# A change to a kernel

A Trainium2 kernel in Tile. Each change is traced through the code before it is run; then its result is given, and at the end why.

## The inputs

From the reference program:

~~~python
kernel_name = 'mk_adj_resnorm_d4_adj_256_372c4f'
~~~

The reference program's inputs, by name, type and shape:

~~~text
x: float32 [4096, 256]
adj: int32 [4096, 4096]
L0_gnn_positions: float32 [4096, 3]
L0_gnn_curv_feats: float32 [4096, 6]
L0_gnn_W: float32 [256, 256]
L0_gnn_a_l: float32 [8, 32]
L0_gnn_a_r: float32 [8, 32]
L0_gnn_Wc: float32 [8, 6]
L0_gnn_gate: float32 []
L1_gnn_W_fc: float32 [256, 256]
L1_gnn_b_fc: float32 [256]
L1_gnn_w_att: float32 [512]
L1_gnn_b_att: float32 []
L2_gnn_W: float32 [4, 256, 64]
L2_gnn_a1: float32 [4, 64]
L2_gnn_a2: float32 [4, 64]
L2_gnn_Wr: float32 [256, 256]
L2_gnn_br: float32 [256]
L2_gnn_gamma: float32 [256]
L2_gnn_beta: float32 [256]
L3_gnn_W0: float32 [256, 256]
L3_gnn_W1: float32 [256, 256]
L3_gnn_a1: float32 [512, 1]
L3_gnn_W2: float32 [256, 256]
L3_gnn_a2: float32 [512, 1]
L3_gnn_W3: float32 [256, 256]
L3_gnn_a3: float32 [512, 1]
~~~

## The kernel

This version passes the check below. Parts that the changes do not touch are left out, as marked.

~~~python
from contextlib import ExitStack
import concourse.bass as bass
import concourse.tile as tile
from concourse import mybir
from concourse._compat import with_exitstack
from concourse.masks import make_identity
F32 = mybir.dt.float32
F32R = mybir.dt.float32r
BF16 = mybir.dt.bfloat16
U8 = mybir.dt.uint8
I32 = mybir.dt.int32
AF = mybir.ActivationFunctionType
ALU = mybir.AluOpType
AX = mybir.AxisListType
PSUM = bass.MemoryType.PSUM
DRAM = bass.MemoryType.DRAM
P = 128
IC = 512
C = 256
EPS = 1e-5
NOT_EDGE = -1e30
SLOT_TILES = [29, 21, 18, 17, 15, 15, 14, 13, 13, 12, 12, 11, 11, 11, 10, 10,
              10, 10, 10, 9, 9, 9, 9, 9, 9, 9, 8, 8, 8, 8, 8, 8]
@with_exitstack
def gnn_stack(ctx: ExitStack, tc: tile.TileContext, a: dict, out: bass.AP):
    nc = tc.nc
    N = out.shape[0]
    NT = N // P
    NIC = N // IC
    ITS = IC // P
    ctx.enter_context(nc.allow_non_contiguous_dma(reason="small parameters and replicated rows"))
    const = ctx.enter_context(tc.tile_pool(name="const", bufs=1))
    carry = ctx.enter_context(tc.tile_pool(name="carry", bufs=2))
    epi = ctx.enter_context(tc.tile_pool(name="epi", bufs=2))
    dram = ctx.enter_context(tc.tile_pool(name="dram", bufs=1, space=DRAM))
    ident = const.tile([P, P], F32, name="ident")
    make_identity(nc, ident)
    ones = const.tile([P, P], F32, name="ones")
    nc.vector.memset(ones, 1.0)
    eps = const.tile([P, 1], F32, name="eps")
    nc.vector.memset(eps, EPS)
    mask_d = dram.tile([NIC, P, NT, IC], U8, name="mask_d")
    def tags(pool, names):
        count = [0]
        def ps(shape, name):
            count[0] += 1
            return pool.tile(shape, F32, name=name, tag=names[count[0] % len(names)])
        return ps
    class Projection:
        def __init__(self, name, nh, scores, nf, w, wt, V=None, f1=None, bias=None, pre=None, extra=None):
            self.name, self.nh, self.nf, self.V, self.f1, self.bias, self.extra = name, nh, nf, V, f1, bias, extra
            self.w, self.wt, self.scores, self.pre = w, wt, scores, pre
            self.f2 = carry.tile([P, NT, nh], F32, name=f"{name}_f2", tag="f2")
            self.xs = carry.tile([P, 2, NT], F32, name=f"{name}_xs", tag="xs")
            self.cs = carry.tile([P, nh, C // nh + 1], F32, name=f"{name}_cs", tag="cs")
        def prepare(self, st, ps):
            self.ps = ps
            nh, nf = self.nh, self.nf
            wp = st.enter_context(tc.tile_pool(name=f"{self.name}_w", bufs=1))
            self.xp = st.enter_context(tc.tile_pool(name=f"{self.name}_x", bufs=2))
            wx = wp.tile([P, 2, C + nf], F32, name="wx")
            nc.gpsimd.dma_start(wx[:, :, 0:C], self.w.rearrange("(k p) o -> p k o", p=P))
            wt = wp.tile([P, 2, C], F32, name="wt")
            nc.gpsimd.dma_start(wt, self.wt.rearrange("(k p) o -> p k o", p=P))
            amat = wp.tile([P, 2, nf], F32, name="amat")
# ... lines 66 to 73 left out
            if self.pre is not None:
                pre = wp.tile([P, 2, C], F32, name="pre")
                nc.gpsimd.dma_start(pre, self.pre.rearrange("(k p) o -> p k o", p=P))
                both = wp.tile([P, 2, C + nf], F32, name="both")
# ... lines 78 to 84 left out
            if self.bias is not None:
                self.bx = wp.tile([P, C + nh], F32, name="bx")
                nc.gpsimd.dma_start(self.bx[:, 0:C], self.bias.partition_broadcast(P))
                bcol = wp.tile([P, 2, 1], F32, name="bcol")
                nc.gpsimd.dma_start(bcol, self.bias.rearrange("(k p o) -> p k o", p=P, o=1))
                wide = wp.tile([P, 2, P], F32, name="bwide")
# ... lines 91 to 95 left out
            if self.extra is not None:
                self.wr = wp.tile([P, 2, C], F32, name="wr")
                nc.gpsimd.dma_start(self.wr, self.extra[0].rearrange("(k p) o -> p k o", p=P))
        def rows(self, T, x):
            nh, ps = self.nh, self.ps
            pt = ps([P, 2, P], "xT_p")
            xT = self.xp.tile([P, 2, P], F32, name="xT")
# ... lines 103 to 126 left out
        def sums(self):
            nh = self.nh
            total = self.xp.tile([P, 2, 1], F32, name="total")
            nc.vector.tensor_reduce(total, self.xs, AX.X, ALU.add)
            wide = self.xp.tile([P, 2, P], F32, name="total_w", bufs=1)
            nc.vector.tensor_copy(wide, total.to_broadcast([P, 2, P]))
            pc = self.ps([P, C], "pc")
            for kt in range(2):
                nc.tensor.matmul(pc, wide[:, kt, :], self.wx[:, kt, 0:C], start=kt == 0, stop=kt == 1)
            nc.vector.memset(self.cs, float(N))
            pc_h, D = pc.rearrange("p (h d) -> p h d", h=nh), C // nh
            if self.bias is None:
                nc.vector.tensor_copy(self.cs[:, :, 0:D], pc_h)
            else:
                nc.vector.scalar_tensor_tensor(self.cs[:, :, 0:D], self.bx[:, 0:C].rearrange("p (h d) -> p h d", h=nh),
                                               float(N), pc_h, ALU.mult, ALU.add)
    def extremes(pool, ps, f2, nh, more=None):
        hl = pool.tile([P, 2 if more is None else 3, nh], F32, name="hl")
# ... lines 145 to 151 left out
        pt = ps([k, P], "spread_p")
        nc.tensor.transpose(pt, hl.rearrange("p a h -> p (a h)"), ident)
        best = pool.tile([k, 1], F32, name="spread_b")
        nc.vector.tensor_reduce(best, pt, AX.X, ALU.max)
        wide = pool.tile([k, P], F32, name="spread_w")
# ... lines 157 to 159 left out
        res = pool.tile([P, hl.shape[1], nh], F32, name="spread_r")
        nc.vector.tensor_copy(res.rearrange("p a h -> p (a h)"), pb)
        return hl, res
    def shifts(pool, high, neg_low, s, name):
        shape = list(high.shape)
        neg_M = pool.tile(shape, F32, name=f"{name}_neg_M")
        nc.vector.tensor_scalar_mul(neg_M, high, -1.0)
        v_shift = pool.tile(shape, F32, name=f"{name}_v_shift")
        nc.vector.tensor_scalar_mul(v_shift, high, -0.75)
        nc.vector.scalar_tensor_tensor(v_shift, neg_low, 0.25, v_shift, ALU.mult, ALU.add)
        sc = pool.tile(shape, F32, name=f"{name}_sc")
        nc.vector.tensor_sub(sc, high, neg_low)
        nc.vector.tensor_scalar_mul(sc, sc, 0.5 * s)
        return neg_M, v_shift, sc
    def row_factors(pool, ps, hl, fT, s, r_d, width, name):
        nh = fT.shape[0]
        ends = pool.tile([nh, 2], F32, name="ends")
        for k in range(2):
            pt = ps([nh, P], "ends_p")
            nc.tensor.transpose(pt, hl[:, k, :], ident)
            nc.vector.tensor_reduce(ends[:, k:k + 1], pt, AX.X, ALU.max)
        neg_M, _, sc = shifts(pool, ends[:, 0:1], ends[:, 1:2], s, name)
        for i in range(0, N, width):
            f = fT[:, i:i + width]
            nc.vector.tensor_scalar(f, f, neg_M, ends[:, 1:2], ALU.max, ALU.min)
            nc.scalar.activation(f, f, AF.Exp, bias=sc, scale=s)
            nc.sync.dma_start(r_d[:, i:i + width], f)
    def moments(y, mv):
        st = epi.tile([P, nc.vector.BN_STATS_DIM], F32, name="bn_st")
        nc.vector.bn_stats(st, y)
        nc.vector.bn_aggr(mv, st)
    def inv_std(mv, rs):
        nc.scalar.activation(rs, mv[:, :, 1], AF.Sqrt, bias=eps)
        nc.vector.reciprocal(rs, rs)
    def normed(dst, y, mv, rs):
        nc.vector.tensor_scalar(dst, y, mv[:, 0:1], rs, ALU.subtract, ALU.mult)
    def elu(o):
        neg = epi.tile([P, C], F32, name="elu_neg")
        nc.vector.tensor_scalar_min(neg, o, 0.0)
        nc.scalar.activation(neg, neg, AF.Exp)
        nc.vector.tensor_scalar_max(o, o, 0.0)
        nc.vector.scalar_tensor_tensor(o, neg, -1.0, o, ALU.add, ALU.add)
    def quotients(num, den, cs, nh, it):
        d = C // nh
        emp = epi.tile([P, 1], F32, name="emp")
        nc.vector.tensor_scalar(emp, den[:, 0, :], 0.0, None, ALU.is_equal)
        fixed = epi.tile([P, nh, d + 1], F32, name="fixed")
        nc.vector.scalar_tensor_tensor(fixed[:, :, 0:d], cs[:, :, 0:d], emp, num, ALU.mult, ALU.add)
        nc.vector.scalar_tensor_tensor(fixed[:, :, d:], cs[:, :, d:], emp, den, ALU.mult, ALU.add)
        rden = epi.tile([P, nh, 1], F32, name="rden")
        nc.vector.reciprocal(rden, fixed[:, :, d:])
        y = epi.tile([P, C], F32, name=f"y{it}", bufs=1)
        nc.vector.tensor_tensor(y.rearrange("p (h d) -> p h d", h=nh), fixed[:, :, 0:d],
                                rden.to_broadcast([P, nh, d]), ALU.mult)
        return y
    def residual_norm(ys, res, dst, i0):
        mv = epi.tile([P, len(ys), 2], F32, name="mv")
        for it, y in enumerate(ys):
            xr = epi.tile([P, C], F32, name="xr")
            nc.sync.dma_start(xr, res[i0 + it * P:i0 + (it + 1) * P, :])
            nc.gpsimd.tensor_add(y, y, xr)
            moments(y, mv[:, it, :])
        rs = epi.tile([P, len(ys)], F32, name="rs")
        inv_std(mv, rs)
        for it, y in enumerate(ys):
            normed(y, y, mv[:, it, :], rs[:, it:it + 1])
            nc.sync.dma_start(dst[i0 + it * P:i0 + (it + 1) * P, :], y)
    def f1_rows(proj, f_d):
        def sink(T, pf):
            f = proj.xp.tile([proj.nh, P], F32, name="f1")
            nc.vector.tensor_copy(f, pf)
            nc.sync.dma_start(f_d[:, T * P:(T + 1) * P], f)
        return sink
    def project_rows(proj, ys, i0):
        for it, y in enumerate(ys):
            proj.rows(i0 // P + it, y)
    H0, D0, CF = 8, 32, 6
    L = 16
    G = P // L
    KF = CF * L
    KD = KF + 1
    VW = H0 * (D0 + 1)
    TW = VW + H0 + KF
    NC = N // P
    BL = 4
    JR = 4
    ON_ACT = 3
    s1 = dram.tile([N, C], F32, name="s1")
    def layer0():
        lin = 1.0 - 0.2
        with ExitStack() as st:
            lp = st.enter_context(tc.tile_pool(name="l0", bufs=1))
            r_d = dram.tile([H0, N], F32, name="r0_d")
            table = dram.tile([N + 1, TW], F32, name="table0")
            cells = a["adjT"].rearrange("j (c i) -> (j c) i", i=P)
            ci = lp.tile([KD, 3, N // L], F32, name="ci")
            nc.vector.memset(ci[KF:KD], 0.0)
            cw = lp.tile([P, NT, H0], F32, name="cw")
            kw = lp.tile([KD, H0, L], F32, name="kw")
            with tc.tile_pool(name="l0_c", bufs=1) as cp, tc.tile_pool(name="l0_cps", bufs=1, space=PSUM) as cps:
                craw = cp.tile([P, N // L // P, KF], F32, name="craw")
                nc.sync.dma_start(craw, a["curv"].rearrange("(a g l) f -> g a (l f)", g=P, l=L))
                cj = cp.tile([CF, N], F32, name="cj")
                nc.sync.dma_start(cj, a["curvT"])
                for k in range(N // L // P):
                    pt = cps.tile([KF, P], F32, name="ci_p")
                    nc.tensor.transpose(pt, craw[:, k, :], ident)
                    nc.vector.tensor_copy(ci[0:KF, 0, k * P:(k + 1) * P], pt)
                nc.vector.tensor_scalar_mul(ci[0:KF, 1, :], ci[0:KF, 0, :], 0.5)
                nc.vector.tensor_scalar_mul(ci[0:KF, 2, :], ci[0:KF, 0, :], -1.0)
                wc = cp.tile([CF, H0], F32, name="wc")
                nc.gpsimd.dma_start(wc, a["L0_WcT"])
                gate = cp.tile([CF, 1], F32, name="gate")
                nc.gpsimd.dma_start(gate, a["L0_gate"][0].partition_broadcast(CF))
                nc.vector.tensor_scalar_mul(wc, wc, gate)
                rep = cp.tile([CF, L, CF], F32, name="rep")
                nc.vector.tensor_copy(rep, ident[0:CF, 0:CF].unsqueeze(1).to_broadcast([CF, L, CF]))
                pj = cps.tile([P, NT, H0], F32, name="cw_p")
                for T in range(NT):
                    nc.tensor.matmul(pj[:, T, :], cj[:, T * P:(T + 1) * P], wc, start=True, stop=True)
                nc.vector.tensor_copy(cw, pj)
                rng = cp.tile([CF, 2], F32, name="rng")
                nc.vector.tensor_reduce(rng[:, 0:1], cj, AX.X, ALU.max)
                nc.vector.tensor_reduce(rng[:, 1:2], cj, AX.X, ALU.min)
                nc.vector.tensor_scalar_mul(rng[:, 1:2], rng[:, 1:2], 0.5)
                nc.vector.tensor_sub(rng[:, 0:1], rng[:, 0:1], rng[:, 1:2])
                pw = cps.tile([KF, H0], F32, name="wc_p")
                nc.tensor.matmul(pw, rep.rearrange("p l f -> p (l f)"), wc, start=True, stop=True)
                wcol = cp.tile([KF, H0], F32, name="wcol")
                nc.vector.tensor_scalar_mul(wcol, pw, 2.0)
                delta = cp.tile([KF, L], F32, name="delta")
                nc.vector.tensor_reduce(delta, ident[0:KF, 0:KF].rearrange("p (l f) -> p l f", f=CF), AX.X, ALU.add)
                nc.vector.tensor_tensor(kw[0:KF], delta.unsqueeze(1).to_broadcast([KF, H0, L]),
                                        wcol.unsqueeze(2).to_broadcast([KF, H0, L]), ALU.mult)
                part = cp.tile([CF, 2, H0, 1], F32, name="wc_part")
                nc.vector.tensor_scalar(part[:, 0, :, 0], wc, 2.0, 0.0, ALU.mult, ALU.max)
                nc.vector.tensor_scalar(part[:, 1, :, 0], wc, 2.0, 0.0, ALU.mult, ALU.min)
                wide = cp.tile([CF, 2, H0, L], F32, name="wc_wide")
                nc.vector.tensor_copy(wide, part.to_broadcast([CF, 2, H0, L]))
                pc = cps.tile([1, H0 * L], F32, name="pc")
                for k in range(2):
                    nc.tensor.matmul(pc, rng[:, k:k + 1], wide[:, k].rearrange("p h l -> p (h l)"), start=k == 0, stop=k == 1)
                neg_pc = cp.tile([1, H0 * L], F32, name="neg_pc")
                nc.vector.tensor_scalar_mul(neg_pc, pc, -1.0)
                nc.sync.dma_start(kw[KF:KD].rearrange("p h l -> p (h l)"), neg_pc)
            kw_flat = kw.rearrange("p h l -> p (h l)")
            far = lp.tile([P, P], BF16, name="far")
            nc.vector.tensor_scalar_mul(far, ident, NOT_EDGE)
            ones_b = lp.tile([P, P], BF16, name="ones_b")
            nc.vector.memset(ones_b, 1.0)
            zeros = lp.tile([P, IC], BF16, name="zeros")
            nc.vector.memset(zeros, 0.0)
            upto = lp.tile([P, P], BF16, name="upto")
            nc.gpsimd.affine_select(upto, ones_b, pattern=[[1, P]], compare_op=ALU.is_ge, fill=0.0, base=0,
                                    channel_multiplier=-1)
            count_i = lp.tile([P, P], I32, name="count_i")
            nc.gpsimd.iota(count_i, pattern=[[1, P]], base=0, channel_multiplier=0)
            count = lp.tile([P, P], BF16, name="count")
            nc.vector.tensor_copy(count, count_i)
            tiles = lp.tile([P, NT], BF16, name="tiles")
            nc.vector.tensor_scalar_add(tiles, count[:, 0:NT], -float(NT))
            row_i = lp.tile([P, 1], I32, name="row_i")
            nc.gpsimd.iota(row_i, pattern=[[0, 1]], base=0, channel_multiplier=1)
            row = lp.tile([P, 1], F32, name="row")
            nc.vector.tensor_copy(row, row_i)
            go_on = lp.tile([P, BL, NT], F32, name="go_on")
            nc.vector.memset(go_on, 1.0)
            nc.vector.memset(go_on[:, :, 0:1], 0.0)
            sizes = lp.tile([P, NC], F32, name="sizes")
            adj_pool = st.enter_context(tc.tile_pool(name="l0_adj", bufs=2))
            lists = st.enter_context(tc.tile_pool(name="l0_list", bufs=2))
            pool = st.enter_context(tc.tile_pool(name="l0_ps", bufs=1, space=PSUM))
            ps = tags(pool, ["pa", "pb"])
            def edges(c):
                ai = adj_pool.tile([P, N], I32, name="ai")
                nc.sync.dma_start(ai, a["adj"][c * P:(c + 1) * P, :])
                ab = adj_pool.tile([P, N], BF16, name="ab")
                for k in range(2):
                    half = slice(k * N // 2, (k + 1) * N // 2)
                    nc.scalar.activation(ab[:, half], ai[:, half], AF.Relu)
                return ab
            def flags(f, k, ab):
                pf = ps([P, NT], "flags")
                for T in range(NT):
                    nc.tensor.matmul(pf[:, T:T + 1], ab[:, T * P:(T + 1) * P], ones_b[:, 0:1], start=True, stop=True)
                nc.vector.tensor_scalar(f[:, k, :], pf, 0.0, None, ALU.is_gt)
            def places(c0, f):
                flat = f.rearrange("p b t -> p (b t)")
                upto_p = ps([P, BL * NT], "upto_p")
                nc.tensor.matmul(upto_p, upto, flat, start=True, stop=True)
                total_p = ps([P, BL * NT], "total_p")
                nc.tensor.matmul(total_p, ones_b, flat, start=True, stop=True)
                x = lists.tile([P, BL * NT], F32, name="place")
                nc.vector.tensor_tensor_scan(x, go_on.rearrange("p b t -> p (b t)"), total_p, 0.0, ALU.mult, ALU.add)
                nc.vector.tensor_copy(sizes[:, c0:c0 + BL], x.rearrange("p (b t) -> p b t", b=BL)[:, :, NT - 1])
                nc.vector.tensor_sub(x, x, total_p)
                nc.vector.tensor_add(x, x, upto_p)
                nc.vector.tensor_mul(x, x, flat)
                xi = lists.tile([P, 3, BL * NT], I32, name="place_i")
                nc.vector.tensor_scalar_add(xi[:, 0], x, -1.0)
                nc.vector.tensor_single_scalar(xi[:, 1], xi[:, 0], 7, op=ALU.arith_shift_right)
                nc.vector.tensor_single_scalar(xi[:, 2], xi[:, 0], P - 1, op=ALU.bitwise_and)
                at = lists.tile([P, 2, BL, NT], BF16, name="place_b", bufs=3)
                nc.vector.tensor_copy(at.rearrange("p k b t -> p k (b t)"), xi[:, 1:])
                return at
            def listed(c, at, b):
                A = SLOT_TILES[c]
                here = lists.tile([P, NT, P], BF16, name="here")
                nc.vector.tensor_tensor(here, count.unsqueeze(1).to_broadcast([P, NT, P]),
                                        at[:, 1, b, :].unsqueeze(2).to_broadcast([P, NT, P]), ALU.is_equal)
                rhs = lists.tile([P, NT, 2, A], BF16, name="rhs")
                nc.vector.tensor_tensor(rhs[:, :, 1, :], count[:, 0:A].unsqueeze(1).to_broadcast([P, NT, A]),
                                        at[:, 0, b, :].unsqueeze(2).to_broadcast([P, NT, A]), ALU.is_equal)
                nc.vector.tensor_tensor(rhs[:, :, 0, :], rhs[:, :, 1, :], tiles.unsqueeze(2).to_broadcast([P, NT, A]),
                                        ALU.mult)
                nc.vector.tensor_scalar_mul(rhs[:, :, 1, :], rhs[:, :, 1, :], row)
                pl = ps([P, 2, A], "list_p")
                for T in range(NT):
                    nc.tensor.matmul(pl, here[:, T, :], rhs[:, T], start=T == 0, stop=T == NT - 1)
                x = lists.tile([P, 2, A], F32, name="list")
                nc.vector.tensor_copy(x, pl)
                nc.vector.scalar_tensor_tensor(x[:, 0], x[:, 0], float(P), x[:, 1], ALU.mult, ALU.add)
                idx = lists.tile([P, 2, A], I32, name="idx", bufs=BL + 2)
                nc.vector.tensor_scalar_add(idx[:, 0], x[:, 0], float(N))
                nc.vector.tensor_scalar(x[:, 1], x[:, 0], float(N), float(N - 1), ALU.add, ALU.min)
                nc.vector.tensor_scalar(idx[:, 1], x[:, 1], float(NC), float(c), ALU.mult, ALU.add)
                return idx
            fs = {}
            ats = {}
            idxs = {}
            def list_step(c):
                if c + 2 * BL < NC:
                    k, b = divmod(c + 2 * BL, BL)
                    if b == 0:
                        fs[k] = lists.tile([P, BL, NT], BF16, name="f")
                    flags(fs[k], b, edges(c + 2 * BL))
                    if b == BL - 1:
                        ats[k] = places(k * BL, fs.pop(k))
                if 0 <= c + BL < NC:
                    k, b = divmod(c + BL, BL)
                    idxs[c + BL] = listed(c + BL, ats[k], b)
            for c in range(-2 * BL, -BL):
                list_step(c)
            with ExitStack() as pr:
                pp = pr.enter_context(tc.tile_pool(name="l0_pro", bufs=1))
                xp = pr.enter_context(tc.tile_pool(name="l0_px", bufs=4))
                pps = pr.enter_context(tc.tile_pool(name="l0_pps", bufs=5, space=PSUM))
                def ps_p(shape, name):
                    return pps.tile(shape, F32, name=name, tag="p")
                V = pp.tile([P, NT, TW], F32, name="V0")
                by_head = V[:, :, 0:VW].rearrange("p t (h d) -> p t h d", h=H0)
                nc.vector.memset(by_head[:, :, :, D0:], 1.0)
                curv = pp.tile([P, NT, 1, CF], F32, name="curv")
                nc.sync.dma_start(curv[:, :, 0, :], a["curv"].rearrange("(t p) f -> p t f", p=P))
                nc.vector.tensor_copy(V[:, :, VW + H0:].rearrange("p t (l f) -> p t l f", f=CF),
                                      curv.to_broadcast([P, NT, L, CF]))
                none = pp.tile([1, TW], F32, name="none")
                nc.vector.memset(none, 0.0)
                nc.sync.dma_start(table[N:N + 1, :], none)
                scores = []
                for h in range(H0):
                    kt, p0 = divmod(h * D0, P)
                    scores.append((kt, p0, D0, h, a["L0_a_r"][h:h + 1, :].rearrange("o d -> d o")))
                    scores.append((kt, p0, D0, H0 + h, a["L0_a_l"][h:h + 1, :].rearrange("o d -> d o")))
                fT = pp.tile([H0, N], F32, name="fT0")
                proj = Projection("p0", H0, scores, 2 * H0, a["L0_Wio"], a["L0_Woi"],
                                  V=lambda T: by_head[:, T, :, 0:D0], f1=lambda T, pf: nc.vector.tensor_copy(fT[:, T * P:(T + 1) * P], pf))
                proj.prepare(pr, ps_p)
                for T in range(NT):
                    xt = xp.tile([P, C], F32, name="xt")
                    nc.sync.dma_start(xt, a["x"][T * P:(T + 1) * P, :])
                    proj.rows(T, xt)
                proj.sums()
                f2, csb = proj.f2, proj.cs
                with tc.tile_pool(name="l0_st", bufs=1) as sp:
                    g = sp.tile([P, NT, H0], F32, name="g0")
# ... lines 436 to 440 left out
                    v = sp.tile([P, NT, H0], F32, name="v0")
                    for h in range(H0):
                        nc.scalar.activation(v[:, :, h], g[:, :, h], AF.Exp, bias=v_shift[:, h:h + 1])
                        nc.scalar.activation(V[:, :, VW + h], f2[:, :, h], AF.Exp, bias=sc[:, h:h + 1], scale=-lin)
                    for T in range(NT):
                        nc.vector.tensor_tensor(by_head[:, T], by_head[:, T],
                                                v[:, T, :].unsqueeze(2).to_broadcast([P, H0, D0 + 1]), ALU.mult)
                        nc.sync.dma_start(table[T * P:(T + 1) * P, :], V[:, T, :])
                    row_factors(sp, ps_p, hl, fT, lin, r_d, N, "l0r")
            for c in range(-BL, 0):
                list_step(c)
            two = st.enter_context(tc.tile_pool(name="l0_two", bufs=2))
            three = st.enter_context(tc.tile_pool(name="l0_three", bufs=3))
            got = st.enter_context(tc.tile_pool(name="l0_got", bufs=10))
            ps_acc = st.enter_context(tc.tile_pool(name="l0_acc", bufs=2, space=PSUM))
            ps_s = st.enter_context(tc.tile_pool(name="l0_s", bufs=2, space=PSUM))
            def mask_bytes(k):
                j, ic = divmod(k, NIC)
                ai = two.tile([P, IC], I32, name="at")
                nc.sync.dma_start(ai, a["adjT"][j * P:(j + 1) * P, ic * IC:(ic + 1) * IC])
                mb = two.tile([P, IC], U8, name="mb")
                nc.vector.tensor_scalar(mb, ai, 0.0, None, ALU.is_gt)
                nc.sync.dma_start(mask_d[ic, :, j, :], mb)
            class Block:
                def __init__(self, c, t0, n, idx):
                    self.c, self.t0, self.n = c, t0, n
                    self.rows, self.far = [], []
                    for k in range(t0, t0 + n):
                        g = got.tile([P, TW], F32, name="g")
                        m = got.tile([P, P], I32, name="m")
                        if idx is None:
                            nc.sync.dma_start(g, table[k * P:(k + 1) * P, :])
                            nc.sync.dma_start(m, a["adjT"][k * P:(k + 1) * P, c * P:(c + 1) * P])
                        else:
                            nc.gpsimd.indirect_dma_start(g[:, :], None, table[:, :],
                                                         bass.IndirectOffsetOnAxis(ap=idx[:, 0, k:k + 1], axis=0))
                            nc.gpsimd.indirect_dma_start(m[:, :], None, cells,
                                                         bass.IndirectOffsetOnAxis(ap=idx[:, 1, k:k + 1], axis=0))
                        self.rows.append(g)
                        self.far.append(m)
                def differences(self):
                    n = self.n * P
                    pt = ps([KF, JR * P], "cj_p")
                    for k, g in enumerate(self.rows):
                        nc.tensor.transpose(pt[:, k * P:(k + 1) * P], g[:, VW + H0:], ident)
                    cj = two.tile([KD, JR * P], F32, name="cj")
                    nc.vector.memset(cj[KF:KD, :], 1.0)
                    nc.scalar.copy(cj[0:KF, 0:n], pt[:, 0:n])
                    self.d = two.tile([KD, G, JR * P], F32, name="d")
                    for g in range(G):
                        k = self.c * G + g
                        if g < G - ON_ACT:
                            nc.vector.tensor_scalar(self.d[:, g, 0:n], cj[:, 0:n], ci[:, 0, k:k + 1], ci[:, 1, k:k + 1],
                                                    ALU.max, ALU.subtract)
                        else:
                            nc.scalar.activation(self.d[:, g, 0:n], cj[:, 0:n], AF.Relu, bias=ci[:, 2, k:k + 1])
                def pair_terms(self, k):
                    ne = three.tile([P, P], BF16, name="ne")
                    nc.scalar.activation(ne, self.far[k], AF.Relu, bias=1.0, scale=-1.0)
                    by_group = ne.rearrange("p (g l) -> p g l", l=L)
                    s = ps_s.tile([P, G, H0, L], F32, name="s")
                    for q in range(0, G, 4):
                        nc.tensor.matmul(s[:, q:q + 4], far,
                                         by_group[:, q:q + 4].unsqueeze(2).to_broadcast([P, 4, H0, L]),
                                         start=True, stop=False)
                        for g in range(q, q + 4):
                            nc.tensor.matmul(s[:, g], self.d[:, g, k * P:(k + 1) * P], kw_flat, start=False, stop=g == q + 3)
                    e = three.tile([P, H0, P], F32, name="e")
                    nc.scalar.activation(e.rearrange("p h (g l) -> p g h l", l=L), s, AF.Exp)
                    return e
            def chunk(c, n, idx, after):
                R = two.tile([P, H0, P], F32, name="R0")
                nc.sync.dma_start(R, r_d[:, c * P:(c + 1) * P].partition_broadcast(P))
                acc = ps_acc.tile([P, H0 // 2, P], F32, name="acc0")
                nc.tensor.matmul(acc, zeros[0:1, 0:P], zeros[0:1, :], start=True, stop=False)
                for t0 in range(0, n, JR):
                    blk = Block(c, t0, min(JR, n - t0), idx)
                    blk.differences()
                    for k in range(blk.n):
                        e = blk.pair_terms(k)
                        g = blk.rows[k]
                        for h in range(H0):
                            nc.vector.scalar_tensor_tensor(e[:, h, :], R[:, h, :], g[:, VW + h:VW + h + 1], e[:, h, :],
                                                           ALU.max, ALU.mult)
                        for h in range(H0):
                            o = 64 * (h % 2)
                            nc.tensor.matmul(acc[o:o + D0 + 1, h // 2, :], g[:, h * (D0 + 1):(h + 1) * (D0 + 1)], e[:, h, :],
                                             start=False, stop=t0 + k == n - 1 and h >= H0 - 2)
                        after()
                sb = two.tile([97, H0 // 2, P], F32, name="sb0")
                nc.any.tensor_copy(sb, acc[0:97])
                pt = ps([P, H0 // 2, P], "sums0")
                for q in range(H0 // 2):
                    nc.tensor.transpose(pt[:, q, 0:97], sb[:, q, :], ident[0:97, 0:97])
                sums = pt.rearrange("p q (b d) -> p (q b) d", b=2)
                return quotients(sums[:, :, 0:D0], sums[:, :, D0:D0 + 1], csb, H0, c % ITS)
            todo = iter(range(NT * NIC))
            def convert():
                k = next(todo, None)
                if k is not None:
                    mask_bytes(k)
            ys = []
            for c in range(NC):
                list_step(c)
                ys.append(chunk(c, SLOT_TILES[c], idxs.pop(c), convert))
                if len(ys) == ITS:
                    residual_norm(ys, a["x"], s1, (c + 1 - ITS) * P)
                    ys = []
            for k in todo:
                mask_bytes(k)
            room = lp.tile([P, NC], F32, name="room")
            for c in range(NC):
                nc.vector.memset(room[:, c:c + 1], float(SLOT_TILES[c] * P))
            nc.vector.tensor_sub(sizes, sizes, room)
            worst = lp.tile([P, 1], F32, name="worst")
            nc.vector.tensor_reduce(worst, sizes, AX.X, ALU.max)
            over = lp.tile([P, 1], I32, name="over")
            nc.vector.tensor_scalar(over, worst, 0.0, None, ALU.is_gt)
            with tc.If(nc.values_load(over[0:1, 0:1], min_val=0, max_val=1) > 0):
                ys = []
                for c in range(NC):
                    ys.append(chunk(c, NT, None, lambda: None))
                    if len(ys) == ITS:
                        residual_norm(ys, a["x"], s1, (c + 1 - ITS) * P)
                        ys = []
    layer0()
    TG = 4
    def masks(pool, ic, nk, T):
        m = pool.tile([P, nk, TG, IC], U8, name="mask")
        for k in range(nk):
            nc.sync.dma_start(m[:, k], mask_d[ic + k, :, T:T + TG, :])
        return m
    def wide_accumulators(pool):
        return [pool.tile([P, C + 2], F32, name="acc", bufs=6) for _ in range(ITS)]
    def wide_quotients(acc, cs):
        return [quotients(t[:, 0:C].unsqueeze(1), t[:, C:C + 1].unsqueeze(1), cs, 1, it) for it, t in enumerate(acc)]
    def vector_scores(pairs):
        return [(kt, 0, P, col, vec[kt * P:(kt + 1) * P, :]) for col, vec in pairs for kt in range(2)]
    s2 = dram.tile([N, C], F32, name="s2")
    s3 = dram.tile([N, C], F32, name="s3")
    V1_d = dram.tile([NT, P, C], F32, name="V1_d")
    with ExitStack() as st:
        xp = st.enter_context(tc.tile_pool(name="l1_px", bufs=4))
        pool = st.enter_context(tc.tile_pool(name="l1_pps", bufs=1, space=PSUM))
        stage = {}
        def staged(T):
            stage[T] = xp.tile([P, 1, C], F32, name="staged")
            return stage[T]
        p1 = Projection("p1", 1, vector_scores([(0, a["L1_w_att"][C:].rearrange("(c o) -> c o", o=1))]), 1,
                        a["L1_Wio"], a["L1_Woi"], V=staged, bias=a["L1_b_fc"])
        p1.prepare(st, tags(pool, [f"p{k}" for k in range(6)]))
        for T in range(NT):
            xt = xp.tile([P, C], F32, name="xt")
            nc.sync.dma_start(xt, s1[T * P:(T + 1) * P, :])
            p1.rows(T, xt)
            nc.gpsimd.dma_start(V1_d[T], stage.pop(T)[:, 0, :])
        p1.sums()
    va = ctx.enter_context(tc.tile_pool(name="va", bufs=1))
    H2, D2 = 4, C // 4
    def layer1(proj, nxt):
        with ExitStack() as st:
            lp = st.enter_context(tc.tile_pool(name="l1", bufs=1))
            two = st.enter_context(tc.tile_pool(name="l1_two", bufs=2))
            work = st.enter_context(tc.tile_pool(name="l1_work", bufs=4))
            pool = st.enter_context(tc.tile_pool(name="l1_ps", bufs=1, space=PSUM))
# ... lines 606 to 608 left out
            v = lp.tile([P, NT], F32, name="v")
            nc.scalar.activation(v, proj.f2[:, :, 0], AF.Exp, bias=v_shift)
            Vp = lp.tile([P, NT, 2, C + 2], F32R, name="Vp")
            for T in range(NT):
                V = work.tile([P, C + 2], F32, name="V")
                nc.sync.dma_start(V[:, 0:C], V1_d[T])
                nc.vector.memset(V[:, C:], 1.0)
                nc.vector.tensor_scalar_mul(V, V, v[:, T:T + 1])
                nc.scalar.copy(Vp[:, T, 0, :], V)
                nc.vector.tensor_sub(Vp[:, T, 1, :], V, Vp[:, T, 0, :])
            for ic in range(NIC):
                acc = wide_accumulators(pool)
                for T in range(NT):
                    if T % TG == 0:
                        m = masks(work, ic, 1, T)
                    w = work.tile([P, IC], F32R, name="w")
                    nc.any.tensor_copy(w, m[:, 0, T % TG, :])
                    for it in range(ITS):
                        for k in range(2):
                            nc.tensor.matmul(acc[it], w[:, it * P:(it + 1) * P], Vp[:, T, k, :],
                                             start=T == 0 and k == 0, stop=T == NT - 1 and k == 1)
                if ic == 0:
                    nxt.prepare(st, ps)
                ys = wide_quotients(acc, proj.cs)
                residual_norm(ys, s1, s2, ic * IC)
                project_rows(nxt, ys, ic * IC)
            nxt.sums()
    vp = ctx.enter_context(tc.tile_pool(name="l2_vec", bufs=1))
    res_d = dram.tile([N, C], F32, name="l2_res")
    gamma = vp.tile([P, C], F32, name="gamma")
    nc.gpsimd.dma_start(gamma, a["L2_gamma"].partition_broadcast(P))
    beta = vp.tile([P, C], F32, name="beta")
    nc.gpsimd.dma_start(beta, a["L2_beta"].partition_broadcast(P))
    br = vp.tile([P, C], F32, name="br")
    nc.gpsimd.dma_start(br, a["L2_br"].partition_broadcast(P))
    def residual(T, pr):
        r = epi.tile([P, C], F32, name="xr")
        nc.vector.tensor_add(r, pr, br)
        nc.gpsimd.dma_start(res_d[T * P:(T + 1) * P, :], r)
    def layer2(proj, f_d, V, nxt):
        nk, s = 2, 1.0 - 0.2
        W = nk * IC
        with ExitStack() as st:
            lp = st.enter_context(tc.tile_pool(name="l2", bufs=1))
            two = st.enter_context(tc.tile_pool(name="l2_two", bufs=2))
            work = st.enter_context(tc.tile_pool(name="l2_work", bufs=3))
            pool = st.enter_context(tc.tile_pool(name="l2_ps", bufs=1, space=PSUM))
            ps = tags(pool, ["pa", "pb"])
            r_d = dram.tile([H2, N], F32, name="l2_r")
            hl, fs = extremes(lp, ps, proj.f2, H2)
            _, v_shift, sc = shifts(lp, fs[:, 0, :], fs[:, 1, :], s, "l2")
            with tc.tile_pool(name="l2_f", bufs=1) as fp:
                fT = fp.tile([H2, N], F32, name="fT2")
                nc.sync.dma_start(fT, f_d)
                row_factors(fp, ps, hl, fT, s, r_d, W, "l2r")
            v = lp.tile([P, NT, H2], F32, name="v")
            t_ = lp.tile([P, NT, H2], F32, name="t_")
# ... lines 666 to 668 left out
            for T in range(NT):
                nc.vector.tensor_tensor(V[:, T], V[:, T], v[:, T, :].unsqueeze(2).to_broadcast([P, H2, D2 + 1]),
                                        ALU.mult)
            num = [[pool.tile([P, IC], F32, name=f"num{q}{k}") for k in range(nk)] for q in range(H2 // 2)]
            den = [pool.tile([P, IC], F32, name=f"den{k}") for k in range(nk)]
            for k in range(nk):
                nc.vector.memset(den[k], 0.0)
            for ic in range(NIC // nk):
                i0 = ic * W
                R = two.tile([P, H2, nk, IC], F32, name="R")
                nc.sync.dma_start(R.rearrange("p h k i -> p h (k i)"), r_d[:, i0:i0 + W].partition_broadcast(P))
                for T in range(NT):
                    if T % TG == 0:
                        m = masks(work, ic * nk, nk, T)
                    ws = []
                    for h in range(H2):
                        w = work.tile([P, nk, IC], F32, name="w", bufs=8)
                        nc.vector.scalar_tensor_tensor(w, R[:, h], t_[:, T, h:h + 1], m[:, :, T % TG, :], ALU.max, ALU.mult)
                        ws.append(w)
                    edge = dict(start=T == 0, stop=T == NT - 1)
                    for q in range(H2 // 2):
                        for k in range(nk):
                            for e in range(2):
                                nc.tensor.matmul(num[q][k][e * D2:(e + 1) * D2, :], V[:, T, 2 * q + e, 0:D2],
                                                 ws[2 * q + e][:, k], **edge)
                    for k in range(nk):
# ... lines 695 to 699 left out
                for k in range(nk):
                    sb = lp.tile([P, H2 // 2 + 1, IC], F32, name=f"sb{k}")
# ... lines 702 to 704 left out
                for k in range(nk):
# ... lines 706 to 708 left out
                        pt = ps([P, H2 // 2 + 1, P], "pt")
# ... lines 710 to 713 left out
                    mv = epi.tile([P, ITS, 2], F32, name="mv")
                    for it, y in enumerate(ys):
                        elu(y)
                        r = epi.tile([P, C], F32, name="xr")
# ... lines 718 to 720 left out
                    rs = epi.tile([P, ITS], F32, name="rs")
# ... lines 722 to 729 left out
    def layer3(n, proj, f_d, V, nxt):
        s = 1.0 - 0.01
        with ExitStack() as st:
            lp = st.enter_context(tc.tile_pool(name=f"l3_{n}", bufs=1))
            two = st.enter_context(tc.tile_pool(name=f"l3_{n}_two", bufs=2))
            work = st.enter_context(tc.tile_pool(name=f"l3_{n}_work", bufs=4))
            pool = st.enter_context(tc.tile_pool(name=f"l3_{n}_ps", bufs=1, space=PSUM))
# ... lines 737 to 739 left out
            v = lp.tile([P, NT], F32, name="v")
            t_ = lp.tile([P, NT], F32, name="t_")
            nc.scalar.activation(v, proj.f2[:, :, 0], AF.Exp, bias=v_shift)
            nc.scalar.activation(t_, proj.f2[:, :, 0], AF.Exp, bias=sc, scale=-s)
            for ic in range(NIC):
                i0 = ic * IC
                R = two.tile([P, IC], F32, name="R")
# ... lines 747 to 750 left out
                for T in range(NT):
# ... lines 752 to 755 left out
                    w = work.tile([P, IC], F32, name="w")
# ... lines 757 to 776 left out
    V2 = va.tile([P, NT, H2, D2 + 1], F32, name="V2", tag="V")
    nc.vector.memset(V2[:, :, :, D2:], 1.0)
    f2_d = dram.tile([H2, N], F32, name="f2_d")
# ... lines 780 to 783 left out
    vb = ctx.enter_context(tc.tile_pool(name="vb", bufs=1))
    def third(n, pool):
        V = pool.tile([P, NT, C + 1], F32, name=f"V3_{n}", tag="V")
        nc.vector.memset(V[:, :, C:], 1.0)
        att = a[f"L3_a{n}"]
        proj = Projection(f"p3_{n}", 1, vector_scores([(0, att[C:]), (1, att[0:C])]), 2, a[f"L3_W{n}io"], a[f"L3_W{n}oi"],
                          V=lambda T: V[:, T, 0:C].unsqueeze(1), pre=a["L3_W0oi"] if n == 1 else None)
        f_d = dram.tile([1, N], F32, name=f"f3_{n}_d")
        proj.f1 = f1_rows(proj, f_d)
        return proj, V, f_d
# ... lines 794 to 799 left out
def kernel(**inputs):
# ... lines 801 to 837 left out
    aps = {
        k: nc.dram_tensor(f"in_{k}", v.shape, mybir.dt.from_np(v.dtype), kind="ExternalInput").ap()
        for k, v in arrays.items()
    }
    out = nc.dram_tensor("out", g["x"].shape, F32, kind="ExternalOutput").ap()
# ... lines 843 to 847 left out
~~~

## The check

Each version is built for the chip and then run in the instruction-level simulator with its race detector on. The run must end, and the outputs must be finite and agree with the reference within bounds. A version can fail by a data race, a semaphore race, a deadlock, NaN or inf, wrong values, a read of memory that it has not written, or a refusal by the build. The simulator fills memory that was never written with NaN and refuses most reads of bytes that still belong to an earlier tile. Tile gives a tile its slot at its first write; tiles of one tag take their slots in the order in which the code first writes them, while other ready work may be reordered; a deadlock over slots is found when the kernel is built.

## Change 1, to the kernel above

~~~diff
--- before.py
+++ after.py
@@ -393,13 +393,17 @@
                     if b == 0:
                         fs[k] = lists.tile([P, BL, NT], BF16, name="f")
                     flags(fs[k], b, edges(c + 2 * BL))
+                    yield
                     if b == BL - 1:
                         ats[k] = places(k * BL, fs.pop(k))
+                        yield
                 if 0 <= c + BL < NC:
                     k, b = divmod(c + BL, BL)
                     idxs[c + BL] = listed(c + BL, ats[k], b)
+                    yield
             for c in range(-2 * BL, -BL):
-                list_step(c)
+                for _ in list_step(c):
+                    pass
             with ExitStack() as pr:
                 pp = pr.enter_context(tc.tile_pool(name="l0_pro", bufs=1))
                 xp = pr.enter_context(tc.tile_pool(name="l0_px", bufs=4))
@@ -448,10 +452,11 @@
                         nc.sync.dma_start(table[T * P:(T + 1) * P, :], V[:, T, :])
                     row_factors(sp, ps_p, hl, fT, lin, r_d, N, "l0r")
             for c in range(-BL, 0):
-                list_step(c)
+                for _ in list_step(c):
+                    pass
             two = st.enter_context(tc.tile_pool(name="l0_two", bufs=2))
             three = st.enter_context(tc.tile_pool(name="l0_three", bufs=3))
-            got = st.enter_context(tc.tile_pool(name="l0_got", bufs=10))
+            got = st.enter_context(tc.tile_pool(name="l0_got", bufs=12))
             ps_acc = st.enter_context(tc.tile_pool(name="l0_acc", bufs=2, space=PSUM))
             ps_s = st.enter_context(tc.tile_pool(name="l0_s", bufs=2, space=PSUM))
             def mask_bytes(k):
@@ -483,17 +488,19 @@
                     pt = ps([KF, JR * P], "cj_p")
                     for k, g in enumerate(self.rows):
                         nc.tensor.transpose(pt[:, k * P:(k + 1) * P], g[:, VW + H0:], ident)
-                    cj = two.tile([KD, JR * P], F32, name="cj")
-                    nc.vector.memset(cj[KF:KD, :], 1.0)
+                    cj = cjs[self.turn]
                     nc.scalar.copy(cj[0:KF, 0:n], pt[:, 0:n])
                     self.d = two.tile([KD, G, JR * P], F32, name="d")
+                    yield
                     for g in range(G):
                         k = self.c * G + g
-                        if g < G - ON_ACT:
+                        if g % 3 < 2 and g < G - 1:
                             nc.vector.tensor_scalar(self.d[:, g, 0:n], cj[:, 0:n], ci[:, 0, k:k + 1], ci[:, 1, k:k + 1],
                                                     ALU.max, ALU.subtract)
                         else:
                             nc.scalar.activation(self.d[:, g, 0:n], cj[:, 0:n], AF.Relu, bias=ci[:, 2, k:k + 1])
+                        if g == G // 2 - 1:
+                            yield
                 def pair_terms(self, k):
                     ne = three.tile([P, P], BF16, name="ne")
                     nc.scalar.activation(ne, self.far[k], AF.Relu, bias=1.0, scale=-1.0)
@@ -508,46 +515,85 @@
                     e = three.tile([P, H0, P], F32, name="e")
                     nc.scalar.activation(e.rearrange("p h (g l) -> p g h l", l=L), s, AF.Exp)
                     return e
-            def chunk(c, n, idx, after):
-                R = two.tile([P, H0, P], F32, name="R0")
-                nc.sync.dma_start(R, r_d[:, c * P:(c + 1) * P].partition_broadcast(P))
-                acc = ps_acc.tile([P, H0 // 2, P], F32, name="acc0")
-                nc.tensor.matmul(acc, zeros[0:1, 0:P], zeros[0:1, :], start=True, stop=False)
-                for t0 in range(0, n, JR):
-                    blk = Block(c, t0, min(JR, n - t0), idx)
-                    blk.differences()
-                    for k in range(blk.n):
+            class Rows:
+                def __init__(self, c):
+                    self.R = two.tile([P, H0, P], F32, name="R0")
+                    nc.sync.dma_start(self.R, r_d[:, c * P:(c + 1) * P].partition_broadcast(P))
+                    self.acc = ps_acc.tile([P, H0 // 2, P], F32, name="acc0")
+                    nc.tensor.matmul(self.acc, zeros[0:1, 0:P], zeros[0:1, :], start=True, stop=False)
+                def weights(self, g, e):
+                    for h in range(H0):
+                        nc.vector.scalar_tensor_tensor(e[:, h, :], self.R[:, h, :], g[:, VW + h:VW + h + 1], e[:, h, :],
+                                                       ALU.max, ALU.mult)
+                def add(self, g, e, last):
+                    for h in range(H0):
+                        o = 64 * (h % 2)
+                        nc.tensor.matmul(self.acc[o:o + D0 + 1, h // 2, :], g[:, h * (D0 + 1):(h + 1) * (D0 + 1)], e[:, h, :],
+                                         start=False, stop=last and h >= H0 - 2)
+                def quotients(self, it):
+                    sb = two.tile([97, H0 // 2, P], F32, name="sb0")
+                    nc.any.tensor_copy(sb, self.acc[0:97])
+                    pt = ps([P, H0 // 2, P], "sums0")
+                    for q in range(H0 // 2):
+                        nc.tensor.transpose(pt[:, q, 0:97], sb[:, q, :], ident[0:97, 0:97])
+                    sums = pt.rearrange("p q (b d) -> p (q b) d", b=2)
+                    return quotients(sums[:, :, 0:D0], sums[:, :, D0:D0 + 1], csb, H0, it)
+            def attention(sizes_of, idx_of, beside):
+                plan = [(c, t0, min(JR, n - t0), n) for c, n in enumerate(sizes_of) for t0 in range(0, n, JR)]
+                blocks = {}
+                ys = []
+                due = []
+                def block(b):
+                    if b < len(plan) and b not in blocks:
+                        c, t0, n, _ = plan[b]
+                        blocks[b] = Block(c, t0, n, idx_of(c))
+                        blocks[b].turn = b % len(cjs)
+                        blocks[b].parts = blocks[b].differences()
+                def end(c, rows):
+                    ys.append(rows.quotients(c % ITS))
+                    if len(ys) == ITS:
+                        residual_norm(ys, a["x"], s1, (c + 1 - ITS) * P)
+                        ys.clear()
+                def sums(rows, g, e, last, c):
+                    rows.add(g, e, last)
+                    if last:
+                        end(c, rows)
+                rows = None
+                for b, (c, t0, n, size) in enumerate(plan):
+                    if t0 == 0:
+                        rows, work = Rows(c), beside(c)
+                    block(b)
+                    block(b + 1)
+                    blk = blocks.pop(b)
+                    for _ in blk.parts:
+                        pass
+                    for k in range(n):
                         e = blk.pair_terms(k)
-                        g = blk.rows[k]
-                        for h in range(H0):
-                            nc.vector.scalar_tensor_tensor(e[:, h, :], R[:, h, :], g[:, VW + h:VW + h + 1], e[:, h, :],
-                                                           ALU.max, ALU.mult)
-                        for h in range(H0):
-                            o = 64 * (h % 2)
-                            nc.tensor.matmul(acc[o:o + D0 + 1, h // 2, :], g[:, h * (D0 + 1):(h + 1) * (D0 + 1)], e[:, h, :],
-                                             start=False, stop=t0 + k == n - 1 and h >= H0 - 2)
-                        after()
-                sb = two.tile([97, H0 // 2, P], F32, name="sb0")
-                nc.any.tensor_copy(sb, acc[0:97])
-                pt = ps([P, H0 // 2, P], "sums0")
-                for q in range(H0 // 2):
-                    nc.tensor.transpose(pt[:, q, 0:97], sb[:, q, :], ident[0:97, 0:97])
-                sums = pt.rearrange("p q (b d) -> p (q b) d", b=2)
-                return quotients(sums[:, :, 0:D0], sums[:, :, D0:D0 + 1], csb, H0, c % ITS)
-            todo = iter(range(NT * NIC))
-            def convert():
-                k = next(todo, None)
-                if k is not None:
-                    mask_bytes(k)
-            ys = []
-            for c in range(NC):
-                list_step(c)
-                ys.append(chunk(c, SLOT_TILES[c], idxs.pop(c), convert))
-                if len(ys) == ITS:
-                    residual_norm(ys, a["x"], s1, (c + 1 - ITS) * P)
-                    ys = []
-            for k in todo:
-                mask_bytes(k)
+                        while due:
+                            sums(*due.pop())
+                        rows.weights(blk.rows[k], e)
+                        due.append((rows, blk.rows[k], e, t0 + k == size - 1, c))
+                        if b + 1 in blocks:
+                            next(blocks[b + 1].parts, None)
+                        next(work, None)
+                    if t0 + n == size:
+                        for _ in work:
+                            pass
+                while due:
+                    sums(*due.pop())
+            cjs = [lp.tile([KD, JR * P], F32, name=f"cj{k}") for k in range(2)]
+            for cj in cjs:
+                nc.vector.memset(cj[KF:KD, :], 1.0)
+            todo = list(range(NT * NIC))
+            def beside(c):
+                for _ in list_step(c):
+                    if todo:
+                        mask_bytes(todo.pop(0))
+                    yield
+                while todo and todo[0] * NC < (c + 1) * NT * NIC:
+                    mask_bytes(todo.pop(0))
+                    yield
+            attention(SLOT_TILES, lambda c: idxs[c], beside)
             room = lp.tile([P, NC], F32, name="room")
             for c in range(NC):
                 nc.vector.memset(room[:, c:c + 1], float(SLOT_TILES[c] * P))
@@ -557,12 +603,7 @@
             over = lp.tile([P, 1], I32, name="over")
             nc.vector.tensor_scalar(over, worst, 0.0, None, ALU.is_gt)
             with tc.If(nc.values_load(over[0:1, 0:1], min_val=0, max_val=1) > 0):
-                ys = []
-                for c in range(NC):
-                    ys.append(chunk(c, NT, None, lambda: None))
-                    if len(ys) == ITS:
-                        residual_norm(ys, a["x"], s1, (c + 1 - ITS) * P)
-                        ys = []
+                attention([NT] * NC, lambda c: None, lambda c: iter(()))
     layer0()
     TG = 4
     def masks(pool, ic, nk, T):
~~~

### Trace

1. The hunks, in the diff's order.
 - `list_step` becomes a generator with three `yield`s. It touches `fs`, `ats`, `idxs`, and PSUM tags pa/pb.
 - Both prologue loops drain it with `for _ in list_step(c): pass`.
 - `got` goes from 10 to 12 slots for tags g and m.
 - `differences` becomes a generator. `cj` comes from `cjs[self.turn]` instead of pool `two`, and its memset leaves the loop. The VectorE/ScalarE split over g changes.
 - `chunk` becomes `Rows` plus `attention`, with one block of look-ahead and a one-entry queue `due`. Tags R0, acc0, sb0, e, g, m and d are involved.
 - `cjs` (two [97, 512] F32 tiles in `lp`), `todo` as a list, and `beside` are added.
 - The fallback inside `tc.If` calls `attention([NT] * NC, ...)`.

2. Sizes: `SLOT_TILES` has 32 entries and `mask_d` is indexed by NT and NIC. NC = NT = 32, N = 4096 and NIC = 8 agree with it.

3. Is any generator left undrained? A bare `list_step(c)` call would now do nothing. The call sites are the two prologue loops and `for _ in list_step(c):` in `beside`; all iterate.
 - c = -8..-5: flags for 0..3, and `places` at c = -5.
 - c = -4..-1: flags for 4..7, `listed` for 0..3, and `places` k=1 at c = -1.
 - c = 0: flags for 8, `listed` for 4 from `ats[1]`, which exists.
 - c = 31: 39 and 35 both fail the bounds, so there are no yields.
 The remainder of `work` is drained under `if t0 + n == size`, before the next chunk begins.

4. Can `idx_of(c)` ask for a missing list? At the last block of chunk c, `block(b + 1)` reads `idxs[c + 1]`, made while chunk c-3 ran (or in the prologue). It is present. Tag idx has BL + 2 = 6 slots. idx(c+4) takes the slot of idx(c-2), whose gathers all precede it in code. `at` has 3 slots: `places` for k runs at c = 4k-5, and reading ends at c = 4k-1. At most two are live. f has two slots and at most one is being filled.

5. Are all mask tiles written? The test `todo[0] * NC < (c + 1) * NT * NIC` is todo[0] < 8(c+1). For c = 0 items 0..7 are reached, for c = 15 up to 127, for c = 31 up to 255. `range(256)` is exhausted, so the later `masks` reads find every byte of `mask_d` written.

6. The plan: chunk 0 has 29 tiles, so t0 = 0, 4, ..., 28, the last with n = 1. `blocks[b].turn` is set before any `next`, and creating the generator runs no body. At b = 0, `for _ in blk.parts` performs all three parts. With n = 4, k = 0 gives block 1's transposes and copy, k = 1 gives g 0..3, k = 2 gives g 4..7, and k = 3 returns None. With n = 1 only the first part of the next block runs early; the remainder is drained on the next trip. Thus d is complete before `pair_terms`.

7. Slots of g and m: could `block(b + 1)` ask for a slot whose reader comes later in code? At its start, block b-1's last row is still in `due`, so at most 1 + 4 + 4 = 9 g tiles are live. With 12 slots, a full new block reuses tiles 12 back. Short blocks only make the older tiles belong to still earlier blocks, already finished. For g the last row added to `due` is at most 9 back. No wait points forward.

8. The other rotations, in code order.
 - e (3): at e_k's write e_{k-1} is in `due`, while e_{k-2} was summed during the previous trip; the reused slot is e_{k-3}'s.
 - d (2): d(b+1) is first written during b at the earliest, in d(b-1)'s slot, whose last `pair_terms` was in b-1.
 - R0 (2): R(c+1) takes R(c-1)'s slot.
 - acc0 (2): `Rows(c + 1)` writes while the last sum of acc(c) is in `due`. The slot is acc(c-1)'s, evacuated at the first k of chunk c. Every chunk has at least 8 tiles.
 - pa and pb have one slot each. Does a PSUM tile stay live across a `yield`? `pt` of `differences` is copied by `nc.scalar.copy` before the yield; `flags`, `places`, `listed` and `Rows.quotients` finish their reads inside one step. `places` holds two at once, one in each tag. `s` is read by Exp before `pair_terms` returns.
 So code order itself is a schedule that never blocks, and the deadlock suspicion closes.

9. The persistent cj: who writes row 96? `nc.vector.memset(cj[KF:KD, :], 1.0)` runs over both tiles before `attention`; later writes touch only `cj[0:KF, 0:n]`. The reads are `cj[:, 0:n]`, all written for that block. Block b+2 reuses b's tile, whose readers (the g loop) are earlier in code, so the write-after-read is on a tracked tile. The fallback still finds row 96 equal to 1. The names cj0 and cj1 are separate tags, like the `num{q}{k}` tiles in their `bufs=1` pool.

10. The engine split: g = 0, 1, 3, 4, 6 go to VectorE; 2, 5, 7 to ScalarE, three as before. Do the forms give different values? VectorE gives max(cj, ci) - 0.5 ci, ScalarE gives max(cj, ci) - ci. These differ by 0.5 ci. With `wcol` = 2 wc this is wc·ci per feature, depending on query row and head but not on j. Group g of chunk c is the same 16 queries in every block, and its engine depends only on g, so the factor multiplies num and den alike. `rden` cancels it, and empty rows keep den = 0. Row 96 gives max(1, 0) - 0 = 1 and Relu(1 + 0) = 1, because `ci[KF:KD]` is zeroed. A shift large enough to overflow depends on data not printed; the form already served groups 5..7 of every chunk.

11. PSUM accumulation: the Trainium skill's PSUM page says a start matmul clears written bits over its bank and quadrants, and that matmul writes land in issue order. `zeros` opens acc over all 128 partitions and 512 columns; every `add` uses `start=False`. The matmuls now interleaved go to s, pa, pb or the other acc slot, all different banks. The delayed sums of chunk c precede the `sb` copy in `end`. Banks: 2 + 2·1 + 2·2 = 8, unchanged. The evacuation read of rows 0..96 lies inside the opened region.

12. Values handed through `due`: the tuple (rows, g, e, last, c) matches `sums(rows, g, e, last, c)`. It carries the old `rows`, so rebinding `rows` at t0 = 0 does no harm. `last` is t0 + k == size - 1; for chunk 0 that is 28 + 0 == 28. `weights` runs before the append, so e is multiplied before its matmul. `end(c, ...)` gets its own c: at c = 3 `residual_norm` uses base 0, then `ys.clear()`. y0 of c = 4 is written after that use. The last chunk is flushed by the closing `while due`. `quotients` inside the method resolves to the outer function, since class scope is skipped.

13. Space: cj moves 4096 bytes from `two` to `lp`, and `got` grows by 2·(1472 + 512) = 3968. Main-phase sum in bytes per partition: const 1056, carry 4672, epi 10624, lp 12224, adj 49152, lists 32000, two 50176, three 13056, got 23808; total 196768. The Trainium skill's SBUF page puts usable space near 208 KiB, 212992, leaving about 16 KB. The prologue's total contains left-out lines of `prepare` and `rows`; its printed part with 4096 more stays near 190 KB.

14. The fallback: `beside` is `iter(())`, so `next(work, None)` and the drain are harmless. idx is None, so `Block` loads directly from `table` and `adjT`. `due` and `blocks` are empty when the first `attention` ends, so nothing half-issued crosses the `If`. The bodies of `extremes`, `layer1` and the rest are partly left out and untouched.

15. Weighing: no fault was found. The riskiest new access is acc(c) being summed after acc(c+1) has been opened, closed by `bufs=2` on `l0_acc` and the `while due` before each append. Second is the once-set row of cj, closed by writes limited to `cj[0:KF, 0:n]`. The forecast is a pass, with residual doubt about numeric range in groups 2 and 5.

Verdict before the run: it passes the check (chance of passing: 89 in 100).

### Result

The version passed the check.

## Why change 1 passed

A near version read memory that it had not written, or went out of bounds:

~~~text
RuntimeError: Attempt to read data for DRAM tensor mask_d_75 accessed memory that's partially uninitialized
~~~

From that version to this one:

~~~diff
--- before.py
+++ after.py
@@ -585,20 +585,14 @@
             for cj in cjs:
                 nc.vector.memset(cj[KF:KD, :], 1.0)
-            todo = iter(range(NT * NIC))
+            todo = list(range(NT * NIC))
             def beside(c):
                 for _ in list_step(c):
-                    k = next(todo, None)
-                    if k is not None:
-                        mask_bytes(k)
+                    if todo:
+                        mask_bytes(todo.pop(0))
                     yield
-                while True:
-                    k = next(todo, None)
-                    if k is None or k * NC >= (c + 1) * NT * NIC:
-                        return
-                    mask_bytes(k)
+                while todo and todo[0] * NC < (c + 1) * NT * NIC:
+                    mask_bytes(todo.pop(0))
                     yield
             attention(SLOT_TILES, lambda c: idxs[c], beside)
-            for k in todo:
-                mask_bytes(k)
             room = lp.tile([P, NC], F32, name="room")
             for c in range(NC):
~~~

The version holds. The easiest place to break was the conversion work spread over chunks: every index in `todo` must reach `mask_bytes`, because `masks` later reads `mask_d`. The guard is `while todo and todo[0] * NC < (c + 1) * NT * NIC:`, which looks at the head before `todo.pop(0)` takes it. An index that belongs to the next chunk stays in the list. At c = 31 the bound admits index 255, so all 256 tiles are written.

The near version took the index first: `k = next(todo, None)`, then tested `k * NC >= (c + 1) * NT * NIC` and returned. At c = 0 it takes 8; 8·32 = 256 reaches the bound of 256, and 8 is lost. The same happens for c = 0 to 30, losing 8, 16, ..., 248: 31 tiles. By `j, ic = divmod(k, NIC)` these are j = 1 to 31 of ic = 0. Its trailing `for k in todo` finds the iterator empty. The message names `mask_d_75` as "partially uninitialized"; the first load, likely `mask_d[ic + k, :, T:T + TG, :]` with ic = 0 and T = 0, meets j = 1 to 3.

The deciding rule, that unwritten memory may as a rule not be read, comes from the check; the lost index comes from Python's iterator in the code.

On a chip. No chip run of this version is shown, and a pass in the simulator leaves that open.

The trace in hindsight. The forecast was right. Step 5 decided it, counting 0 to 7, up to 127 and up to 255 from the head test, though it did not set out why testing before taking matters. Step 15 is false in "residual doubt about numeric range in groups 2 and 5": group 5 was already on ScalarE, since the old test `g < G - ON_ACT` put 5, 6 and 7 there. Only group 2 moved to ScalarE, and group 6 moved to VectorE. The byte sum of step 13 recounts to 196768. The result settles, for this build and input, the slot, space and numeric doubts on the paths that ran; whether the fallback ran is not shown. The prologue's space in step 13 rested partly on left-out lines, and the separate tags of `cj0` and `cj1` in step 9 on an analogy.

To carry over. When work shared among chunks is drawn from one queue up to a bound, check whether the index that fails the bound is only looked at or already taken, and count that every index is processed by the last chunk.
